# A change to a kernel

A Trainium2 kernel in raw Bass. Each change is traced through the code before it is run; then its result is given, and at the end why.

## The inputs

From the reference program:

~~~python
kernel_name = 'mk_xattn_ffn_d1_seqx_r8_bc0f2d'
~~~

The reference program's inputs, by name, type and shape:

~~~text
x: float32 [16, 128, 256]
ctx_2048: float32 [16, 128, 256]
L0_xattn_time_decay: float32 [256]
L0_xattn_time_first: float32 [256]
L0_ffn_gate_w: float32 [704, 256]
L0_ffn_up_w: float32 [704, 256]
L0_ffn_down_w: float32 [256, 704]
L0_ffn_gate_s: float32 [704]
L0_ffn_up_s: float32 [704]
L0_ffn_down_s: float32 [256]
~~~

## The kernel

This version passes the check below.

~~~python
from contextlib import ExitStack
import concourse.bass as bass
from concourse import mybir
ALU = mybir.AluOpType
ACT = mybir.ActivationFunctionType
F32 = mybir.dt.float32
F32R = mybir.dt.float32r
I32 = mybir.dt.int32
AX_X = mybir.AxisListType.X
P = 128
B, T, C = 16, 128, 256
INTER = 704
CC = C // P
UB = 2
UT = UB * T
UNITS = B // UB
GU = 2
GT = GU * UT
GROUPS = UNITS // GU
SEG = CC * UB
PITCH = T + 1
FULL = INTER // P
REST = INTER - FULL * P
MC = FULL + 1
GUC = 2 * FULL + 1
EPS = 1e-5
F_MAX = 70.0
V_TD, V_TF, V_GS, V_US, V_DS = 0, CC, 2 * CC, 2 * CC + MC, 2 * CC + 2 * MC
V_N = V_DS + CC
assert 2 * REST == P and GT == 512
def build(nc, x_tok, x_ch, v_ch, w_gu, w_d, vecs, out_ch):
    with ExitStack() as ctx:
        def sb(name, shape, dt=F32):
            return ctx.enter_context(nc.sbuf_tensor(name, shape, dt))
        def psum(name, shape):
            return ctx.enter_context(nc.psum_tensor(name, shape, F32))
        def sem(name):
            return ctx.enter_context(nc.semaphore(name))
        xt = sb("xt", [P, B, C])
        xc = sb("xc", [P, CC, B * T])
        vc = sb("vc", [P, CC, B * T])
        wgu = sb("wgu", [P, CC * GUC * P])
        wgu_hi = sb("wgu_hi", [P, CC, GUC, P], F32R)
        wgu_lo = sb("wgu_lo", [P, CC, GUC, P], F32R)
        wd = sb("wd", [P, MC * C])
        wd_hi = sb("wd_hi", [P, MC, C], F32R)
        wd_lo = sb("wd_lo", [P, MC, C], F32R)
        vec = sb("vec", [P, V_N])
        ident = sb("ident", [P, P])
        ones = sb("ones", [P, 1])
        mhalf = sb("mhalf", [P, UB])
        decay = sb("decay", [P, SEG, PITCH])
        edc = sb("edc", [P, CC])
        dcol = sb("dcol", [P, CC])
        tfc = sb("tfc", [P, CC])
        nsc = sb("nsc", [P, CC])
        fcol = sb("fcol", [P, CC])
        wany = sb("wany", [P, 2])
        flag = sb("flag", [1, 1], I32)
        st1 = sb("st1", [P, UB, 6])
        mv1 = sb("mv1", [P, 2, UB, 2])
        ve1 = sb("ve1", [P, 2, UB])
        rs1 = sb("rs1", [P, 2, UB])
        kn = sb("kn", [P, 2, UB, C])
        ek = sb("ek", [P, 2, SEG, PITCH])
        pk = sb("pk", [P, 2, SEG, PITCH])
        sa = sb("sa", [P, SEG, PITCH])
        sbb = sb("sbb", [P, SEG, PITCH])
        num = sb("num", [P, 2, SEG, T])
        den = sb("den", [P, 2, SEG, T])
        lden = sb("lden", [P, SEG, T])
        rden = sb("rden", [P, 2, SEG, T])
        yk = sb("yk", [P, SEG, T])
        st2 = sb("st2", [P, UB, 6])
        mv2 = sb("mv2", [P, UB, 2])
        ve2 = sb("ve2", [P, UB])
        rs2 = sb("rs2", [P, UB])
        nb2 = sb("nb2", [P, UB])
        nt = sb("nt", [P, UB, C])
        xh = sb("xh", [P, 2, CC, GT], F32R)
        xl = sb("xl", [P, 2, CC, GT], F32R)
        sil = sb("sil", [P, 2, GT])
        h = sb("h", [P, 2, GT])
        hh = sb("hh", [P, FULL, GT], F32R)
        hl = sb("hl", [P, FULL, GT], F32R)
        hx = sb("hx", [P, GT], F32R)
        ps_k = psum("ps_k", [P, CC, UB, T])
        ps_x = psum("ps_x", [P, 512])
        ps_f = psum("ps_f", [P, 2, 2, GT])
        ps_d = psum("ps_d", [P, CC, GT])
        s_vec = sem("s_vec")
        s_xt = [sem(f"s_xt{g}") for g in range(GROUPS)]
        s_xc = [sem(f"s_xc{g}") for g in range(GROUPS)]
        s_vc = [sem(f"s_vc{g}") for g in range(GROUPS)]
        s_wgu, s_wd = sem("s_wgu"), sem("s_wd")
        s_out = sem("s_out")
        s_const = sem("s_const")
        s_ident = sem("s_ident")
        s_ones = sem("s_ones")
        s_zero = sem("s_zero")
        s_edc, s_dcol, s_tfc, s_f = sem("s_edc"), sem("s_dcol"), sem("s_tfc"), sem("s_f")
        s_decay = sem("s_decay")
        s_whi = sem("s_whi")
        s_wany, s_wcnt, s_flag = (sem(n) for n in ("s_wany", "s_wcnt", "s_flag"))
        s_wlo = sem("s_wlo")
        s_st1, s_mv1, s_ve1, s_rs1, s_kn = (sem(n) for n in ("s_st1", "s_mv1", "s_ve1", "s_rs1", "s_kn"))
        s_kT, s_ek, s_pk, s_pad = (sem(n) for n in ("s_kT", "s_ek", "s_pk", "s_pad"))
        s_sb, s_sa, s_den, s_num, s_ln, s_rd, s_yk, s_x1 = (sem(n) for n in (
            "s_sb", "s_sa", "s_den", "s_num", "s_ln", "s_rd", "s_yk", "s_x1"))
        s_x1T, s_st2, s_mv2, s_ve2, s_rs2, s_nb2, s_nt, s_nT, s_xh, s_xl = (sem(n) for n in (
            "s_x1T", "s_st2", "s_mv2", "s_ve2", "s_rs2", "s_nb2", "s_nt", "s_nT", "s_xh", "s_xl"))
        s_gu, s_sil, s_h, s_hh, s_hl, s_dn = (sem(n) for n in ("s_gu", "s_sil", "s_h", "s_hh", "s_hl", "s_dn"))
        s_hx = sem("s_hx")
        s_fin = sem("s_fin")
        def unit_cols(u):
            return slice(u * UT, (u + 1) * UT)
        def unit_view(t, u):
            return t[:, :, unit_cols(u)].rearrange("p c (b t) -> p c b t", t=T)
        def seqs(t):
            return t.rearrange("p (c b) t -> p c b t", c=CC)
        block = ctx.enter_context(nc.Block())
        @block.sync
        def _(sp):
            def load_group(g):
                bs = slice(g * GU * UB, (g + 1) * GU * UB)
                ts = slice(g * GT, (g + 1) * GT)
                sp.dma_start(xt[:, bs, :], x_tok[bs, :, :].rearrange("b t c -> t b c")).then_inc(s_xt[g], 16)
                sp.dma_start(vc[:, :, ts], v_ch[:, ts].rearrange("(k p) n -> p k n", p=P)).then_inc(s_vc[g], 16)
                sp.dma_start(xc[:, :, ts], x_ch[:, ts].rearrange("(k p) n -> p k n", p=P)).then_inc(s_xc[g], 16)
            sp.dma_start(vec[:, :], vecs).then_inc(s_vec, 16)
            load_group(0)
            sp.dma_start(wgu[:, :], w_gu).then_inc(s_wgu, 16)
            sp.dma_start(wd[:, :], w_d).then_inc(s_wd, 16)
            for g in range(1, GROUPS):
                load_group(g)
            for g in range(GROUPS):
                for c in range(CC):
                    sp.wait_ge(s_fin, CC * g + c + 1)
                    sp.dma_start(out_ch[c * P:(c + 1) * P, g * GT:(g + 1) * GT],
                                 xc[:, c, g * GT:(g + 1) * GT]).then_inc(s_out, 16)
            sp.wait_ge(s_out, 16 * GROUPS * CC)
        @block.gpsimd
        def _(pool):
            nc.gpsimd.memset(mhalf[:, :], -0.5).then_inc(s_const, 1)
            nc.gpsimd.memset(ident[:, :], 0.0).then_inc(s_const, 1)
            pool.wait_ge(s_const, 2)
            nc.gpsimd.affine_select(out=ident[:, :], in_=ident[:, :], compare_op=ALU.not_equal, fill=1.0,
                                    base=0, pattern=[[-1, P]], channel_multiplier=1).then_inc(s_ident, 1)
            def rstd1(u):
                pool.wait_ge(s_ve1, u + 1)
                if u >= 2:
                    pool.wait_ge(s_kn, u - 1)
                nc.gpsimd.tensor_tensor(rs1[:, u % 2, :], ve1[:, u % 2, :], mhalf[:, :], ALU.pow).then_inc(s_rs1, 1)
            def weigh(u):
                pool.wait_ge(s_ek, u + 1)
                if u % GU == 0:
                    pool.wait_ge(s_vc[u // GU], 16)
                if u >= 2:
                    pool.wait_ge(s_num, u - 1)
                v = vc[:, :, unit_cols(u)].rearrange("p c (b t) -> p c b t", t=T)
                nc.gpsimd.tensor_tensor(seqs(pk[:, u % 2, :, 1:PITCH]), seqs(ek[:, u % 2, :, 1:PITCH]), v,
                                        ALU.mult).then_inc(s_pk, 1)
            def mix(u):
                pool.wait_ge(s_num, u + 1)
                pool.wait_ge(s_rd, u + 1)
                if u >= 1:
                    pool.wait_ge(s_x1, u)
                nc.gpsimd.tensor_tensor(yk[:, :, :], num[:, u % 2, :, :], rden[:, u % 2, :, :],
                                        ALU.mult).then_inc(s_yk, 1)
                if u % GU == 0:
                    pool.wait_ge(s_xc[u // GU], 16)
                pool.wait_ge(s_yk, u + 1)
                nc.gpsimd.tensor_tensor(unit_view(xc, u), unit_view(xc, u), seqs(yk[:, :, :]),
                                        ALU.add).then_inc(s_x1, 1)
            def rstd2(u):
                pool.wait_ge(s_ve2, u + 1)
                if u >= 1:
                    pool.wait_ge(s_nt, u)
                nc.gpsimd.tensor_tensor(rs2[:, :], ve2[:, :], mhalf[:, :], ALU.pow).then_inc(s_rs2, 1)
            def low(g, m):
                n = MC * g + m
                pool.wait_ge(s_hh, n + 1)
                if g >= 1:
                    pool.wait_ge(s_dn, n - MC + 1)
                nc.gpsimd.tensor_tensor(hl[:, m, :], h[:, m % 2, :], hh[:, m, :].bitcast(F32),
                                        ALU.subtract).then_inc(s_hl, 1)
            def weights_low():
                pool.wait_ge(s_flag, 1)
                found = pool.value_load(flag[0:1, 0:1], min_val=0, max_val=P * (CC * GUC * P + MC * C))
                pool.wait_ge(s_whi, 2)
                with pool.If(found > 0):
                    for raw, hi, lo in ((wgu[:, :], wgu_hi[:, :, :, :].rearrange("p c m n -> p (c m n)"),
                                         wgu_lo[:, :, :, :].rearrange("p c m n -> p (c m n)")),
                                        (wd[:, :], wd_hi[:, :, :].rearrange("p m n -> p (m n)"),
                                         wd_lo[:, :, :].rearrange("p m n -> p (m n)"))):
                        nc.gpsimd.tensor_tensor(lo, raw, hi.bitcast(F32), ALU.subtract).then_inc(s_wlo, 1)
                with pool.Else():
                    pool.nop()
            PLAN.gpsimd(weights_low=weights_low, rstd1=rstd1, weigh=weigh, mix=mix, rstd2=rstd2, low=low)
        @block.scalar
        def _(act):
            nc.scalar.preload_act_table_set("natural_log_exp_and_others")
            act.wait_ge(s_vec, 16)
            nc.scalar.activation(edc[:, :], vec[:, V_TD:V_TD + CC], ACT.Exp).then_inc(s_edc, 1)
            act.wait_ge(s_edc, 1)
            nc.scalar.activation(dcol[:, :], edc[:, :], ACT.Exp, scale=-1.0).then_inc(s_dcol, 1)
            act.wait_ge(s_tfc, 2)
            nc.scalar.activation(fcol[:, :], tfc[:, :], ACT.Exp).then_inc(s_f, 1)
            def expk(u):
                act.wait_ge(s_kT, u + 1)
                if u >= 2:
                    act.wait_ge(s_num, u - 1)
                for c in range(CC):
                    last = nc.scalar.activation(ek[:, u % 2, c * UB:(c + 1) * UB, 1:PITCH], ps_k[:, c, :, :],
                                                ACT.Exp, bias=nsc[:, c:c + 1])
                last.then_inc(s_ek, 1)
            def recip(u):
                act.wait_ge(s_den, u + 1)
                if u >= 1:
                    act.wait_ge(s_rd, u)
                nc.scalar.activation(lden[:, :, :], den[:, u % 2, :, :], ACT.Ln).then_inc(s_ln, 1)
                act.wait_ge(s_ln, u + 1)
                if u >= 2:
                    act.wait_ge(s_yk, u - 1)
                nc.scalar.activation(rden[:, u % 2, :, :], lden[:, :, :], ACT.Exp, scale=-1.0).then_inc(s_rd, 1)
            def norm2(u):
                act.wait_ge(s_nb2, u + 1)
                if u >= 1:
                    act.wait_ge(s_nT, u)
                for b in range(UB):
                    last = nc.scalar.activation(nt[:, b, :], ps_x[:, b * C:(b + 1) * C], ACT.Identity,
                                                scale=rs2[:, b:b + 1], bias=nb2[:, b:b + 1])
                last.then_inc(s_nt, 1)
            def high_n(u):
                g = u // GU
                act.wait_ge(s_nT, u + 1)
                if g >= 2:
                    act.wait_ge(s_gu, MC * (g - 1))
                o = (u % GU) * UT
                nc.scalar.activation(xh[:, g % 2, :, o:o + UT], ps_x[:, :].rearrange("p (c n) -> p c n", c=CC),
                                     ACT.Copy).then_inc(s_xh, 1)
            def silu(g, m):
                n = MC * g + m
                act.wait_ge(s_gu, n + 1)
                if n >= 2:
                    act.wait_ge(s_h, n - 1)
                if m < FULL:
                    nc.scalar.activation(sil[:, m % 2, :], ps_f[:, m % 2, 0, :], ACT.Silu,
                                         scale=vec[:, V_GS + m:V_GS + m + 1]).then_inc(s_sil, 1)
                else:
                    nc.scalar.activation(sil[REST:P, m % 2, :], ps_f[0:REST, m % 2, 0, :], ACT.Silu,
                                         scale=vec[0:REST, V_GS + m:V_GS + m + 1]).then_inc(s_sil, 1)
            def high_h(g, m):
                n = MC * g + m
                act.wait_ge(s_h, n + 1)
                if g >= 1:
                    act.wait_ge(s_dn, n - MC + 1)
                if m < FULL:
                    nc.scalar.activation(hh[:, m, :], h[:, m % 2, :], ACT.Copy).then_inc(s_hh, 1)
                else:
                    nc.scalar.activation(hx[REST:P, :], h[REST:P, m % 2, :], ACT.Copy).then_inc(s_hh, 1)
            PLAN.scalar(load=lambda: nc.scalar.preload_act_table_set("natural_log_exp_and_others"), expk=expk, recip=recip, norm2=norm2, high_n=high_n, silu=silu, high_h=high_h)
        @block.vector
        def _(dve):
            nc.vector.memset(decay[:, :, :], 0.0).then_inc(s_zero, 1)
            nc.vector.memset(ones[:, :], 1.0).then_inc(s_ones, 1)
            dve.wait_ge(s_vec, 16)
            nc.vector.tensor_scalar(tfc[:, :], vec[:, V_TF:V_TF + CC], F_MAX, None, ALU.min).then_inc(s_tfc, 1)
            dve.wait_ge(s_tfc, 1)
            nc.vector.tensor_scalar(nsc[:, :], tfc[:, :], 0.0, -1.0, ALU.max, ALU.mult).then_inc(s_tfc, 1)
            def decay_tile():
                dve.wait_ge(s_zero, 1)
                dve.wait_ge(s_dcol, 1)
                for c in range(CC):
                    cols = decay[:, c * UB:(c + 1) * UB, 2:PITCH]
                    last = nc.vector.tensor_scalar(cols, cols, dcol[:, c:c + 1], None, ALU.add)
                last.then_inc(s_decay, 1)
            def weights_high(k):
                dve.wait_ge((s_wgu, s_wd)[k], 16)
                dst = (wgu_hi[:, :, :, :].rearrange("p c m n -> p (c m n)"), wd_hi[:, :, :].rearrange("p m n -> p (m n)"))[k]
                nc.vector.tensor_copy(dst, (wgu, wd)[k][:, :]).then_inc(s_whi, 1)
            def weights_check():
                dve.wait_ge(s_whi, 2)
                for k, (w, hi, lo) in enumerate((
                        (wgu[:, :], wgu_hi[:, :, :, :].rearrange("p c m n -> p (c m n)"),
                         wgu_lo[:, :, :, :].rearrange("p c m n -> p (c m n)")),
                        (wd[:, :], wd_hi[:, :, :].rearrange("p m n -> p (m n)"),
                         wd_lo[:, :, :].rearrange("p m n -> p (m n)")))):
                    nc.vector.scalar_tensor_tensor(lo, w, 0.0, hi.bitcast(F32), ALU.bypass, ALU.not_equal,
                                                   accum_out=wany[:, k:k + 1]).then_inc(s_wany, 1)
            def publish():
                dve.wait_ge(s_wcnt, 1)
                nc.vector.tensor_copy(flag[:, :], ps_d[0:1, 0, 0:1]).then_inc(s_flag, 1)
            def stats1(u):
                if u % GU == 0:
                    dve.wait_ge(s_xt[u // GU], 16)
                if u >= 1:
                    dve.wait_ge(s_mv1, u)
                for b in range(UB):
                    last = nc.vector.bn_stats(st1[:, b, :], xt[:, u * UB + b, :])
                last.then_inc(s_st1, 1)
                dve.wait_ge(s_st1, u + 1)
                for b in range(UB):
                    last = nc.vector.bn_aggr(mv1[:, u % 2, b, :], st1[:, b, :])
                last.then_inc(s_mv1, 1)
                dve.wait_ge(s_mv1, u + 1)
                if u >= 2:
                    dve.wait_ge(s_rs1, u - 1)
                nc.vector.tensor_scalar(ve1[:, u % 2, :], mv1[:, u % 2, :, 1], EPS, None, ALU.add).then_inc(s_ve1, 1)
            def norm1(u):
                dve.wait_ge(s_rs1, u + 1)
                if u >= 2:
                    dve.wait_ge(s_kT, u - 1)
                for b in range(UB):
                    last = nc.vector.tensor_scalar(kn[:, u % 2, b, :], xt[:, u * UB + b, :], mv1[:, u % 2, b, 0:1],
                                                   rs1[:, u % 2, b:b + 1], ALU.subtract, ALU.mult)
                last.then_inc(s_kn, 1)
            def scan(u):
                s = u % 2
                dve.wait_ge(s_ek, u + 1)
                nc.vector.tensor_copy(ek[:, s, :, 0:1], ek[:, s, :, 1:2]).then_inc(s_pad, 1)
                dve.wait_ge(s_pk, u + 1)
                nc.vector.tensor_copy(pk[:, s, :, 0:1], pk[:, s, :, 1:2]).then_inc(s_pad, 1)
                if u == 0:
                    dve.wait_ge(s_decay, 1)
                else:
                    dve.wait_ge(s_num, u)
                dve.wait_ge(s_pad, 2 * u + 2)
                flat = [t.rearrange("p q t -> p (q t)") for t in (sbb[:, :, :], sa[:, :, :], decay[:, :, :],
                                                                  ek[:, s, :, :], pk[:, s, :, :])]
                nc.vector.tensor_tensor_scan(flat[0], flat[2], flat[3], 0.0, ALU.mult, ALU.add).then_inc(s_sb, 1)
                nc.vector.tensor_tensor_scan(flat[1], flat[2], flat[4], 0.0, ALU.mult, ALU.add).then_inc(s_sa, 1)
            def ratio(u):
                s = u % 2
                if u == 0:
                    dve.wait_ge(s_f, 1)
                if u >= 2:
                    dve.wait_ge(s_ln, u - 1)
                dve.wait_ge(s_sb, u + 1)
                for c in range(CC):
                    q = slice(c * UB, (c + 1) * UB)
                    last = nc.vector.scalar_tensor_tensor(den[:, s, q, :], ek[:, s, q, 1:PITCH], fcol[:, c:c + 1],
                                                          sbb[:, q, 0:T], ALU.mult, ALU.add)
                last.then_inc(s_den, 1)
                if u >= 2:
                    dve.wait_ge(s_yk, u - 1)
                dve.wait_ge(s_sa, u + 1)
                dve.wait_ge(s_den, u + 1)
                for c in range(CC):
                    q = slice(c * UB, (c + 1) * UB)
                    last = nc.vector.scalar_tensor_tensor(num[:, s, q, :], pk[:, s, q, 1:PITCH], fcol[:, c:c + 1],
                                                          sa[:, q, 0:T], ALU.mult, ALU.add)
                last.then_inc(s_num, 1)
            def stats2(u):
                dve.wait_ge(s_x1T, u + 1)
                if u >= 1:
                    dve.wait_ge(s_mv2, u)
                for b in range(UB):
                    last = nc.vector.bn_stats(st2[:, b, :], ps_x[:, b * C:(b + 1) * C])
                last.then_inc(s_st2, 1)
                dve.wait_ge(s_st2, u + 1)
                if u >= 1:
                    dve.wait_ge(s_nb2, u)
                for b in range(UB):
                    last = nc.vector.bn_aggr(mv2[:, b, :], st2[:, b, :])
                last.then_inc(s_mv2, 1)
                dve.wait_ge(s_mv2, u + 1)
                if u >= 1:
                    dve.wait_ge(s_rs2, u)
                nc.vector.tensor_scalar(ve2[:, :], mv2[:, :, 1], EPS, None, ALU.add).then_inc(s_ve2, 1)
            def bias2(u):
                dve.wait_ge(s_rs2, u + 1)
                if u >= 1:
                    dve.wait_ge(s_nt, u)
                nc.vector.scalar_tensor_tensor(nb2[:, :], mv2[:, :, 0], -1.0, rs2[:, :], ALU.mult,
                                               ALU.mult).then_inc(s_nb2, 1)
            def low_n(u):
                g = u // GU
                dve.wait_ge(s_xh, u + 1)
                if g >= 2:
                    dve.wait_ge(s_gu, MC * (g - 1))
                o = (u % GU) * UT
                nc.vector.tensor_tensor(xl[:, g % 2, :, o:o + UT], ps_x[:, :].rearrange("p (c n) -> p c n", c=CC),
                                        xh[:, g % 2, :, o:o + UT].bitcast(F32), ALU.subtract).then_inc(s_xl, 1)
            def gated(g, m):
                n = MC * g + m
                dve.wait_ge(s_sil, n + 1)
                if n >= 2:
                    dve.wait_ge(s_hh, n - 1)
                    if (n - 2) % MC < FULL:
                        dve.wait_ge(s_hl, (n - 2) // MC * FULL + (n - 2) % MC + 1)
                r = slice(0, P) if m < FULL else slice(REST, P)
                part = 1 if m < FULL else 0
                nc.vector.scalar_tensor_tensor(h[r, m % 2, :], ps_f[r, m % 2, part, :], vec[r, V_US + m:V_US + m + 1],
                                               sil[r, m % 2, :], ALU.mult, ALU.mult).then_inc(s_h, 1)
            def low_rest(g):
                n = MC * g + FULL
                dve.wait_ge(s_hh, n + 1)
                if g >= 1:
                    dve.wait_ge(s_dn, n - MC + 1)
                nc.vector.tensor_tensor(hx[0:REST, :], h[REST:P, FULL % 2, :], hx[REST:P, :].bitcast(F32),
                                        ALU.subtract).then_inc(s_hx, 1)
            def finish(g):
                dve.wait_ge(s_dn, MC * (g + 1))
                dve.wait_ge(s_x1, GU * (g + 1))
                ts = slice(g * GT, (g + 1) * GT)
                for c in range(CC):
                    nc.vector.scalar_tensor_tensor(xc[:, c, ts], ps_d[:, c, :], vec[:, V_DS + c:V_DS + c + 1],
                                                   xc[:, c, ts], ALU.mult, ALU.add).then_inc(s_fin, 1)
            PLAN.vector(decay_tile=decay_tile, weights_high=weights_high, weights_check=weights_check, publish=publish, stats1=stats1,
                        norm1=norm1, scan=scan, ratio=ratio, stats2=stats2, bias2=bias2, low_n=low_n, gated=gated,
                        low_rest=low_rest, finish=finish)
        @block.tensor
        def _(pe):
            def k_T(u):
                pe.wait_ge(s_kn, u + 1)
                if u == 0:
                    pe.wait_ge(s_ident, 1)
                else:
                    pe.wait_ge(s_ek, u)
                for b in range(UB):
                    for c in range(CC):
                        last = nc.tensor.transpose(ps_k[:, c, b, :], kn[:, u % 2, b, c * P:(c + 1) * P], ident[:, :])
                last.then_inc(s_kT, 1)
            def x1_T(u):
                pe.wait_ge(s_x1, u + 1)
                if u >= 1:
                    pe.wait_ge(s_xl, u)
                for b in range(UB):
                    for c in range(CC):
                        t0 = u * UT + b * T
                        last = nc.tensor.transpose(ps_x[:, b * C + c * P:b * C + (c + 1) * P], xc[:, c, t0:t0 + T],
                                                   ident[:, :])
                last.then_inc(s_x1T, 1)
            def n_T(u):
                pe.wait_ge(s_nt, u + 1)
                for b in range(UB):
                    for c in range(CC):
                        last = nc.tensor.transpose(ps_x[:, c * UT + b * T:c * UT + (b + 1) * T],
                                                   nt[:, b, c * P:(c + 1) * P], ident[:, :])
                last.then_inc(s_nT, 1)
            def gate_up(g, m, weights):
                n = MC * g + m
                if m == 0:
                    pe.wait_ge(s_xl, GU * (g + 1))
                if n >= 2:
                    pe.wait_ge(s_h, n - 1)
                for part, tile in (((0, m), (1, FULL + m)) if m < FULL else ((0, 2 * FULL),)):
                    todo = [(w, c, x) for w in weights for c in range(CC) for x in (xh, xl)]
                    for i, (w, c, x) in enumerate(todo):
                        last = nc.tensor.matmul(ps_f[:, m % 2, part, :], w[0][:, c, tile, :], x[:, g % 2, c, :],
                                                start=i == 0, stop=i == len(todo) - 1)
                last.then_inc(s_gu, 1)
            def down(g, m, weights):
                n = MC * g + m
                if m == 0 and g >= 1:
                    pe.wait_ge(s_fin, CC * g)
                if m < FULL:
                    pe.wait_ge(s_hl, FULL * g + m + 1)
                else:
                    pe.wait_ge(s_hx, g + 1)
                for c in range(CC):
                    todo = [(w, a) for w in weights for a in ((hh[:, m, :], hl[:, m, :]) if m < FULL else (hx[:, :],))]
                    for i, (w, a) in enumerate(todo):
                        last = nc.tensor.matmul(ps_d[:, c, :], w[1][:, m, c * P:(c + 1) * P], a,
                                                start=m == 0 and i == 0, stop=m == MC - 1 and i == len(todo) - 1)
                last.then_inc(s_dn, 1)
            def count():
                pe.wait_ge(s_ones, 1)
                pe.wait_ge(s_wany, 2)
                nc.tensor.matmul(ps_d[0:1, 0, 0:1], ones[:, :], wany[:, 0:1], start=True, stop=False)
                nc.tensor.matmul(ps_d[0:1, 0, 0:1], ones[:, :], wany[:, 1:2], start=False, stop=True).then_inc(s_wcnt, 1)
            def iteration(g, weights):
                PLAN.tensor(g, weights, k_T=k_T, x1_T=x1_T, n_T=n_T, gate_up=gate_up, down=down, count=count)
            high = (wgu_hi, wd_hi)
            k_T(0)
            iteration(-2, None)
            iteration(-1, None)
            pe.wait_ge(s_whi, 2)
            pe.wait_ge(s_flag, 1)
            found = pe.value_load(flag[0:1, 0:1], min_val=0, max_val=P * (CC * GUC * P + MC * C))
            with pe.If(found > 0):
                pe.wait_ge(s_wlo, 2)
                for g in range(GROUPS):
                    iteration(g, [high, (wgu_lo, wd_lo)])
            with pe.Else():
                for g in range(GROUPS):
                    iteration(g, [high])
            pe.nop()
class PLAN:
    @staticmethod
    def units(g):
        return [GU * g + i for i in range(GU)] if 0 <= g < GROUPS else [None] * GU
    @staticmethod
    def gpsimd(weights_low, rstd1, weigh, mix, rstd2, low):
        def on(f, *a):
            if a[0] is not None:
                f(*a)
        rstd1(0)
        rstd1(1)
        for g in range(-2, GROUPS):
            r0, r1 = PLAN.units(g + 2)
            l0, l1 = PLAN.units(g + 1)
            n0, n1 = PLAN.units(g + 3)
            ff = g if g >= 0 else None
            on(mix, l0)
            on(weigh, r0)
            on(mix, l1)
            on(weigh, r1)
            if ff is not None:
                low(g, 0)
            on(rstd2, l0)
            if ff is not None:
                low(g, 1)
                low(g, 2)
            on(rstd2, l1)
            if ff is not None:
                low(g, 3)
            on(rstd1, n0)
            if ff is not None:
                low(g, 4)
            on(rstd1, n1)
            if g == -1:
                weights_low()
    @staticmethod
    def scalar(load, expk, recip, norm2, high_n, silu, high_h):
        def on(f, *a):
            if a[0] is not None:
                f(*a)
        for g in range(-2, GROUPS):
            r0, r1 = PLAN.units(g + 2)
            l0, l1 = PLAN.units(g + 1)
            if g >= 0 and r0 is not None or l0 is not None:
                load()
            on(expk, r0)
            on(recip, l0)
            on(expk, r1)
            on(recip, l1)
            ff = g >= 0
            if ff:
                silu(g, 0)
                silu(g, 1)
                high_h(g, 0)
            on(norm2, l0)
            if ff:
                silu(g, 2)
                high_h(g, 1)
            on(high_n, l0)
            if ff:
                silu(g, 3)
                high_h(g, 2)
            on(norm2, l1)
            if ff:
                silu(g, 4)
                high_h(g, 3)
            on(high_n, l1)
            if ff:
                silu(g, 5)
                high_h(g, 4)
                high_h(g, 5)
    @staticmethod
    def vector(decay_tile, weights_high, weights_check, publish, stats1, norm1, scan, ratio, stats2, bias2, low_n, gated,
               low_rest, finish):
        def on(f, *a):
            if a[0] is not None:
                f(*a)
        stats1(0)
        stats1(1)
        norm1(0)
        norm1(1)
        decay_tile()
        for g in range(-2, GROUPS):
            r0, r1 = PLAN.units(g + 2)
            l0, l1 = PLAN.units(g + 1)
            n0, n1 = PLAN.units(g + 3)
            ff = g >= 0
            if ff:
                gated(g, 0)
            on(scan, r0)
            if ff:
                gated(g, 1)
            on(ratio, r0)
            on(stats2, l0)
            on(scan, r1)
            on(bias2, l0)
            if ff:
                gated(g, 2)
            on(ratio, r1)
            on(low_n, l0)
            if g == -1:
                publish()
            if ff:
                gated(g, 3)
            on(stats2, l1)
            on(stats1, n0)
            on(bias2, l1)
            on(stats1, n1)
            if ff:
                gated(g, 4)
            if g == -2:
                weights_high(0)
                weights_high(1)
                weights_check()
            on(norm1, n0)
            on(low_n, l1)
            on(norm1, n1)
            if ff:
                gated(g, 5)
                low_rest(g)
                finish(g)
    @staticmethod
    def tensor(g, weights, k_T, x1_T, n_T, gate_up, down, count):
        def on(f, *a):
            if a[0] is not None:
                f(*a)
        r0, r1 = PLAN.units(g + 2)
        l0, l1 = PLAN.units(g + 1)
        n0, n1 = PLAN.units(g + 3)
        ff = g >= 0
        on(k_T, r1)
        if ff:
            gate_up(g, 0, weights)
            gate_up(g, 1, weights)
        on(x1_T, l0)
        if ff:
            gate_up(g, 2, weights)
            down(g, 0, weights)
        on(n_T, l0)
        if g == -1:
            count()
        if ff:
            gate_up(g, 3, weights)
            down(g, 1, weights)
        on(x1_T, l1)
        if ff:
            gate_up(g, 4, weights)
            down(g, 2, weights)
        on(n_T, l1)
        if ff:
            gate_up(g, 5, weights)
            down(g, 3, weights)
            down(g, 4, weights)
        on(k_T, n0)
        if ff:
            down(g, 5, weights)
def kernel(x, ctx_2048, L0_xattn_time_decay, L0_xattn_time_first, L0_ffn_gate_w, L0_ffn_up_w, L0_ffn_down_w,
           L0_ffn_gate_s, L0_ffn_up_s, L0_ffn_down_s):
    import numpy as np
    import concourse.bacc as bacc
    from concourse.bass_utils import run_bass_kernel_spmd
    x, v = np.asarray(x), np.asarray(ctx_2048)
    cut = FULL * P
    def tiles(w, n):
        return w.reshape(n, P, -1).transpose(1, 0, 2)
    gT, uT = np.asarray(L0_ffn_gate_w).T, np.asarray(L0_ffn_up_w).T
    gu = np.concatenate([gT[:, :cut], uT[:, :cut], gT[:, cut:], uT[:, cut:]], axis=1)
    dT = np.asarray(L0_ffn_down_w).T
    dT = np.concatenate([dT[:cut], dT[cut:], dT[cut:]], axis=0)
    gs, us = np.asarray(L0_ffn_gate_s), np.asarray(L0_ffn_up_s)
    cols = [np.asarray(L0_xattn_time_decay), np.asarray(L0_xattn_time_first), np.concatenate([gs, gs[cut:]]),
            np.concatenate([us, us[cut:]]), np.asarray(L0_ffn_down_s)]
    arrays = {
        "x_tok": x,
        "x_ch": x.reshape(B * T, C).T,
        "v_ch": v.reshape(B * T, C).T,
        "w_gu": tiles(gu, CC).reshape(P, CC * GUC * P),
        "w_d": tiles(dT, MC).reshape(P, MC * C),
        "vecs": np.concatenate([a.reshape(-1, P) for a in cols], axis=0).T,
    }
    arrays = {k: np.ascontiguousarray(a) for k, a in arrays.items()}
    nc = bacc.Bacc("TRN2", target_bir_lowering=False, num_devices=1)
    args = [nc.dram_tensor(k, a.shape, F32, kind="ExternalInput").ap() for k, a in arrays.items()]
    out = nc.dram_tensor("out_ch", (C, B * T), F32, kind="ExternalOutput").ap()
    build(nc, *args, out)
    r = run_bass_kernel_spmd(nc, [arrays], core_ids=[0])
    return np.ascontiguousarray(r.results[0]["out_ch"].T).reshape(B, T, C)
~~~

## The check

Each version is built for the chip and then run in the instruction-level simulator with its race detector on. The run must end, and the outputs must be finite and agree with the reference within bounds. A version can fail by a data race, a semaphore race, a deadlock, NaN or inf, wrong values, a read of memory that it has not written, or a refusal by the build. The simulator fills memory that was never written with NaN and refuses most reads of bytes that still belong to an earlier tile.

## Change 1, to the kernel above

~~~diff
--- before.py
+++ after.py
@@ -71,6 +71,9 @@
         lden = sb("lden", [P, SEG, T])
         rden = sb("rden", [P, 2, SEG, T])
         yk = sb("yk", [P, SEG, T])
+        tk = sb("tk", [P, SEG, T])
+        zk = sb("zk", [P, SEG, T])
+        s_tk,s_z=sem("s_tk"),sem("s_z")
         st2 = sb("st2", [P, UB, 6])
         mv2 = sb("mv2", [P, UB, 2])
         ve2 = sb("ve2", [P, UB])
@@ -167,11 +170,13 @@
                     pool.wait_ge(s_x1, u)
                 nc.gpsimd.tensor_tensor(yk[:, :, :], num[:, u % 2, :, :], rden[:, u % 2, :, :],
                                         ALU.mult).then_inc(s_yk, 1)
+                nc.gpsimd.tensor_tensor(tk[:, :, :], den[:, u % 2, :, :], rden[:, u % 2, :, :],
+                                        ALU.mult).then_inc(s_tk, 1)
                 if u % GU == 0:
                     pool.wait_ge(s_xc[u // GU], 16)
-                pool.wait_ge(s_yk, u + 1)
-                nc.gpsimd.tensor_tensor(unit_view(xc, u), unit_view(xc, u), seqs(yk[:, :, :]),
-                                        ALU.add).then_inc(s_x1, 1)
+                pool.wait_ge(s_z, u + 1)
+                nc.gpsimd.tensor_tensor(unit_view(xc, u), unit_view(xc, u), seqs(zk[:, :, :]),
+                                        ALU.subtract).then_inc(s_x1, 1)
             def rstd2(u):
                 pool.wait_ge(s_ve2, u + 1)
                 if u >= 1:
@@ -221,7 +226,7 @@
                 nc.scalar.activation(lden[:, :, :], den[:, u % 2, :, :], ACT.Ln).then_inc(s_ln, 1)
                 act.wait_ge(s_ln, u + 1)
                 if u >= 2:
-                    act.wait_ge(s_yk, u - 1)
+                    act.wait_ge(s_tk, u - 1)
                 nc.scalar.activation(rden[:, u % 2, :, :], lden[:, :, :], ACT.Exp, scale=-1.0).then_inc(s_rd, 1)
             def norm2(u):
                 act.wait_ge(s_nb2, u + 1)
@@ -335,7 +340,7 @@
                 if u == 0:
                     dve.wait_ge(s_f, 1)
                 if u >= 2:
-                    dve.wait_ge(s_ln, u - 1)
+                    dve.wait_ge(s_tk, u - 1)
                 dve.wait_ge(s_sb, u + 1)
                 for c in range(CC):
                     q = slice(c * UB, (c + 1) * UB)
@@ -351,6 +356,10 @@
                     last = nc.vector.scalar_tensor_tensor(num[:, s, q, :], pk[:, s, q, 1:PITCH], fcol[:, c:c + 1],
                                                           sa[:, q, 0:T], ALU.mult, ALU.add)
                 last.then_inc(s_num, 1)
+            def zz(u):
+                dve.wait_ge(s_tk, u + 1)
+                nc.vector.scalar_tensor_tensor(zk[:, :, :], tk[:, :, :], -2.0, yk[:, :, :], ALU.add,
+                                               ALU.mult).then_inc(s_z, 1)
             def stats2(u):
                 dve.wait_ge(s_x1T, u + 1)
                 if u >= 1:
@@ -408,7 +417,7 @@
                     nc.vector.scalar_tensor_tensor(xc[:, c, ts], ps_d[:, c, :], vec[:, V_DS + c:V_DS + c + 1],
                                                    xc[:, c, ts], ALU.mult, ALU.add).then_inc(s_fin, 1)
             PLAN.vector(decay_tile=decay_tile, weights_high=weights_high, weights_check=weights_check, publish=publish, stats1=stats1,
-                        norm1=norm1, scan=scan, ratio=ratio, stats2=stats2, bias2=bias2, low_n=low_n, gated=gated,
+                        norm1=norm1, scan=scan, ratio=ratio, zz=zz, stats2=stats2, bias2=bias2, low_n=low_n, gated=gated,
                         low_rest=low_rest, finish=finish)
         @block.tensor
         def _(pe):
@@ -559,7 +568,7 @@
                 high_h(g, 4)
                 high_h(g, 5)
     @staticmethod
-    def vector(decay_tile, weights_high, weights_check, publish, stats1, norm1, scan, ratio, stats2, bias2, low_n, gated,
+    def vector(decay_tile, weights_high, weights_check, publish, stats1, norm1, scan, ratio, zz, stats2, bias2, low_n, gated,
                low_rest, finish):
         def on(f, *a):
             if a[0] is not None:
@@ -576,11 +585,13 @@
             ff = g >= 0
             if ff:
                 gated(g, 0)
+            on(zz, l0)
             on(scan, r0)
             if ff:
                 gated(g, 1)
             on(ratio, r0)
             on(stats2, l0)
+            on(zz, l1)
             on(scan, r1)
             on(bias2, l0)
             if ff:
~~~

### Trace

1. The hunks in order.
- Allocations: new SBUF tiles `tk`, `zk`, each [P, SEG, T] = [128, 4, 128] fp32, 2 KiB per partition; new semaphores `s_tk`, `s_z`.
- `mix` on gpsimd: after `yk`, a second product `tk = den * rden`, incrementing `s_tk`; the wait `s_yk >= u+1` is replaced by `s_z >= u+1`; the update of `xc` becomes `xc - zk`.
- `recip` on scalar: the guard of `rden` moves from `s_yk >= u-1` to `s_tk >= u-1`.
- `ratio` on vector: the guard of `den` moves from `s_ln >= u-1` to `s_tk >= u-1`. The guard of `num` stays `s_yk >= u-1`.
- New `zz(u)` on vector: waits `s_tk >= u+1`, then `zk = (tk - 2) * yk`, incrementing `s_z`.
- PLAN.vector: parameter `zz`; `on(zz, l0)` before `scan(r0)`, `on(zz, l1)` before `scan(r1)`.

2. Arithmetic. With r ≈ 1/den, y = num·r and t = den·r, zk = (t-2)·y, so xc - zk = xc + y(2 - t). This is one Newton step on the reciprocal and gives the same quantity more accurately. The sign agrees with `ALU.subtract` taking in0 - in1, as `low` uses it (`h - hh`). In `zz`, (in0 add scalar) mult in1 gives (tk + -2.0)·yk. The values are right if ordered.

3. Space. The largest tiles per partition: `xt` 16 KiB, `xc` 16, `vc` 16; `wgu` with GUC = 11: 2·11·128·4 = 11264 B, three times = 33792; `wd` 6·256·4 = 6144, three times = 18432. `decay`, `sa`, `sbb`: 4·129·4 = 2064 each, 6192; `ek`, `pk` 4128 each, 8256. `num`, `den`, `rden` 4096 each, 12288; `lden`, `yk` 4096. `kn` 4096, `nt` 2048, `xh`, `xl` 8192 each, `sil`, `h` 4096 each, `hh`, `hl` 10240 each, `hx` 2048. Sum: 49152 + 33792 + 18432 + 6192 + 8256 + 12288 + 4096 + 4096 + 2048 + 16384 + 8192 + 20480 + 2048 = 185456, plus about 1 KiB of small tiles: roughly 186.5 KB. With 4096 more, about 190.6 KB. The Trainium skill's page on SBUF gives about 208 KiB (212992 B) usable. It fits. Semaphores rise by two from roughly 70, below the 256 on the core, of which some are reserved.

4. Is `yk` complete when `zz` reads it? `zz(u)` waits only on `s_tk >= u+1`, not on `s_yk`. The `yk` instruction and the `tk` instruction are consecutive on gpsimd with no wait between. On gpsimd, the Trainium skill's GPSIMD page says eight cores each start instruction N+1 as soon as their share of N is done, and completion of an instruction needs all eight cores. Core k handles its 16 partitions in order, so when `tk` is complete on all cores, each core has finished its share of `yk` before. The queue is strict FIFO per Q7. So completion of `tk` implies completion of `yk` on that page's account: per core, it "starts instruction N+1 as soon as it finishes its share of N". A detector that models in-order completion per engine accepts this.

5. Does the passing code rely on in-order completion of the same engine elsewhere? `expk` puts its increment only on the last of CC activations, and `norm1`, `ratio`, `bn_stats` on the last of two; readers wait for that one increment. There the detector must credit earlier instructions of the same engine with completion at a later one's increment. For gpsimd, `weights_low` increments twice and waits for 2, so no such example on that engine; the per-core FIFO statement of step 4 carries it.

6. `yk` overwrite: `mix(u+1)` writes `yk` after `s_x1 >= u+1`, which follows `xc` update u, which waited `s_z >= u+1`, after `zz(u)` read `yk` and `tk`. So the `tk` overwrite is also ordered. `zk` overwrite: `zz(u+1)` waits `s_tk >= u+2`; that `tk` comes after gpsimd's wait `s_x1 >= u+1`, which is completion of the reader of `zk(u)`. Closed by `pool.wait_ge(s_x1, u)`.

7. `rden` slot: `recip(u)` writes `rden[u%2]`, previously read by `yk(u-2)` and `tk(u-2)`. It waits `s_tk >= u-1`, the completion of tk(u-2), with yk before it on the same cores. Closed. `den` slot: `ratio(u)` writes after `s_tk >= u-1`, so tk(u-2) has read. The Ln read of den(u-2) by scalar came before rden(u-2), which tk(u-2) waited for through `s_rd`; scalar also waits `s_ln` before that Exp. Transitively closed. `lden`: unchanged guard `s_rd >= u`.

8. `tk(u)` reads `den[u%2]`: it follows `s_num >= u+1`, and num comes after `s_den >= u+1` on vector. Closed. `num` slot still guarded by `s_yk >= u-1`, and `num` is read by yk only. All gpsimd operands are in SBUF, so legal; `zz` has SBUF inputs starting at partition 0, no quadrant mismatch.

9. Deadlock: the vector order against gpsimd. Units: g=-2: r=(0,1), l=None. Vector: scan0, ratio0, scan1, ratio1. Gpsimd: weigh0, weigh1. Scalar: expk0, expk1. ratio(0), ratio(1) need no `s_tk`. g=-1: r=(2,3), l=(0,1). Gpsimd: mix0, weigh2, mix1, weigh3, rstd2(0), rstd2(1). Scalar: expk2, recip0, expk3, recip1, norm2(0)...
Vector: zz0, scan2, ratio2, stats2(0), zz1, scan3, bias2(0), ratio3.

10. Is zz0 satisfiable? It needs tk(0): `s_num >= 1` done at g=-2; `s_rd >= 1` from recip0, after expk2. expk2 waits `s_kT >= 3` and `s_num >= 1`. k_T(2) is run by the tensor engine at the end of iteration -2 (n0 = unit 2) and needs kn(2), from `on(norm1, n0)` at the end of vector's g=-2, with rstd1(2) on gpsimd at g=-2. k_T(2) also needs `s_ek >= 2`. All before zz0. So zz0 runs, then mix0's `xc` update, x1(0).

11. After zz0: scan2 needs ek2 (done) and pk2: weigh2 after mix0. Good. ratio2 needs `s_tk >= 1`, done. stats2(0) needs x1_T(0), after x1(0) and in iteration -1 after k_T(3), which waits kn3 and `s_ek >= 3`: satisfied. Then zz1 needs tk(1): gpsimd mix1 after weigh2, needing `s_num >= 2`, `s_rd >= 2` from recip1, after expk3. expk3 waits `s_kT >= 4` and `s_num >= 2`: satisfied. recip1 waits `s_den >= 2` and `s_rd >= 1`. Good. scan3 then needs weigh3, after mix1, after zz1. Good. Moving bias2(0) later is none: it still precedes ratio3, and rstd2(0) on gpsimd follows weigh3, which needs only zz1, ek3, and `s_num >= 2`.

12. Middle trip g=0: r=(4,5), l=(2,3). Vector: gated(0,0), zz2, scan4, gated(0,1), ratio4, stats2(2), zz3, scan5, bias2(2), gated(0,2). zz2 needs recip2 on scalar: expk4 (kT5, `s_num >= 3`), then recip2; `yk`'s guard is `s_x1 >= 2`. Scalar's silu comes after recip3, but gated(0,0) precedes zz2 on vector and waits `s_sil >= 1`, after expk5 and recip3. expk5 waits `s_num >= 4` (ratio3, g=-1) and kT6; recip3 waits `s_den >= 4`, `s_rd >= 3`, and `s_tk >= 2` for u=3. tk(1) is done at g=-1. recip2 needs `s_tk >= 1`. No dependence on zz2, so gated(0,0) proceeds.

13. k_T(5) is first in tensor iteration 0, needing kn5 from g=-1's end and `s_ek >= 5` from expk4. gate_up(0,0) follows. zz3 needs mix3 after weigh4, whose guard is `s_num >= 3`; fine. gpsimd low(0,0) comes after weigh5, which needs mix3 and zz3; gated(0,2) waits `s_hl >= 1`, and stands after zz3. Good. x1_T(2) follows gate_up(0,1), which needs no vector item beyond xl; stats2(2) before zz3 is met.

14. Last trip g=3: r=l=None, so no zz; at g=2, l=(6,7), r=None: zz6, zz7 run, with mix6, mix7 unblocked. Eight zz calls match eight mix calls. Semaphores `s_tk`, `s_z` have one producer engine each, single increments, so no semaphore ambiguity.

15. Forecast: it passes. The riskiest access is the `zz` read of `yk` under only `s_tk`; it closes by the gpsimd per-core order in `mix`, where `yk` precedes `tk` over the same partitions. A residual doubt is how strictly the detector judges that unwaited order.

Verdict before the run: it passes the check (chance of passing: 83 in 100).

### Result

The version passed the check.

## Why change 1 passed

A near version deadlocked:

~~~text
DeadlockException: Deadlock detected!
simulate(): machine quiescent with 18 timeline(s) still parked — deadlock:
  Core 0: PL waits for DVE, DVE waits for PL.
  The program has branches, so an instruction said to be still to come may never run.
  Core 0: PL is stuck at I-124 (TensorTensor, kernel.py:178): s_z (Sem101) is 1 and must be >= 2. DVE I-705 (TensorScalarPtr, kernel.py:361) would add 1, but comes 4 instructions after I-699, whe
~~~

From that version to this one:

~~~diff
--- before.py
+++ after.py
@@ -592,6 +592,6 @@
             on(ratio, r0)
             on(stats2, l0)
+            on(zz, l1)
             on(scan, r1)
-            on(zz, l1)
             on(bias2, l0)
             if ff:
~~~

The place most easily broken is where `zz` stands in the vector order. On gpsimd, `mix(l1)` precedes `weigh(r1)`, and `mix` now stops at `pool.wait_ge(s_z, u + 1)`. On vector, `scan(r1)` stops at `dve.wait_ge(s_pk, u + 1)`, which only `weigh(r1)` can satisfy. So `zz(l1)` must be issued before `scan(r1)`; `on(zz, l1)` above `on(scan, r1)` does that. At g = -1 the chain is `tk(1)`, `zz(1)`, the `xc` update of `mix(1)`, `weigh(3)`, `scan(3)`, with no edge back.

The near version put `on(zz, l1)` after `on(scan, r1)`. Its message fits u = 1: PL stuck with `s_z` at 1 and needing 2, while DVE I-705, which would add 1, comes after I-699. I-699 is likely the wait in `scan(3)` for `s_pk`; the message is cut off there. That closes the cycle "PL waits for DVE, DVE waits for PL".

The rule comes from the code: each engine issues its list in order, so a producer must not stand behind a wait that depends on it. Buffer reuse is closed separately: `pool.wait_ge(s_x1, u)` protects `yk`, `tk` and `zk`, and the `s_tk >= u - 1` waits protect `den` and `rden`.

The trace in hindsight. The deciding step is 11: "scan3 then needs weigh3, after mix1, after zz1." That is the chain the near version reverses, so the trace reached the real risk, although step 15 ranked the `zz` read of `yk` under only `s_tk` as riskier.



The pass settles the open doubt of step 15 for the checker: it accepted `zz` reading `yk` behind `s_tk` alone. A simulator pass does not settle it for the chip; there the argument is step 4's, that each Q7 core finishes its share of the `yk` product before its share of the `tk` product, over the same partitions. Not run on a chip.

To carry over. When a change sends part of one engine's step through a second engine and back, check that the second engine issues its part before any wait that depends on what the first engine issues after that step; here `zz(l1)` had to precede `scan(r1)`.
